# A change to a kernel

A Trainium2 kernel in raw Bass. Each change is traced through the code before it is run; then its result is given, and at the end why.

## The inputs

From the reference program:

~~~python
kernel_name = 'mk_cond_seq_d1_seqx_r4_0988b1'
~~~

The reference program's inputs, by name, type and shape:

~~~text
x: float32 [8, 512, 256]
itok_B_6_14: int32 [8]
L0_cond_ln_g: float32 [256]
L0_cond_ln_b: float32 [256]
L0_cond_subj_emb: float32 [32, 64]
L0_cond_hyp_w1: float32 [64, 128]
L0_cond_hyp_b1: float32 [128]
L0_cond_hyp_w2: float32 [128, 128]
L0_cond_hyp_b2: float32 [128]
L0_cond_sty_w1: float32 [128, 64]
L0_cond_sty_b1: float32 [64]
L0_cond_sty_w2: float32 [64, 512]
L0_cond_sty_b2: float32 [512]
L0_cond_router_w: float32 [256, 8]
L0_cond_exp_w1: float32 [8, 256, 1024]
L0_cond_exp_b1: float32 [8, 1024]
L0_cond_exp_w2: float32 [8, 1024, 256]
L0_cond_exp_b2: float32 [8, 256]
~~~

## The kernel

This version passes the check below. Parts that the changes do not touch are left out, as marked.

~~~python
from contextlib import ExitStack
import concourse.bass as bass
from concourse import mybir
F32 = mybir.dt.float32
F16 = mybir.dt.float16
I32 = mybir.dt.int32
ALU = mybir.AluOpType
ACT = mybir.ActivationFunctionType
AX_X = mybir.AxisListType.X
P = 128
B, T, D = 8, 512, 256
E, FF = 8, 1024
NSUBJ, SE, SH = 32, 64, 128
N = B * T
KD = D // P
FC = FF // P
JB = T // P
NJ = N // P
BP = 4
EP = 32
PARTS = ((0, BP * JB), (BP * JB, NJ))
NBLK = E * NJ
NH = NBLK // P
TILES = (2 * N + E * (P - 1)) // P
ROWS = N + P + 8
HROW = D + E
WSCALE = 64.0
LN_EPS, T_EPS = 1e-5, 1e-8
UNIT = 2 * FF
UNITS = 2 * E
CHUNK = 512
NSLOT = 8
NHG = 4
NQ = UNIT // CHUNK
FIRST = [(0, 0), (0, 2), (0, 1), (0, 3), (1, 0), (1, 1), (1, 2), (1, 3)]
CHUNKS = 2 * E * (UNIT // CHUNK)
# ... lines 37 to 40 left out
P_SW2 = P_SW1 + SH // 2
P_RW = P_SW2 + 2 * D
P_SUBJ = P_RW + KD * EP
P_END = P_SUBJ + SE
C_ID, C_SLOT, C_NEGT, C_SLOTCOL, C_Q, C_DJ, C_DESC, C_TOK2, C_T1024 = 0, 128, 256, 328, 400, 401, 405, 413, 415
C_KEY = C_T1024 + 72
C_LAST = C_KEY + E
C_EPS = C_LAST + NH * E
C_END = C_EPS + 2
def moe_kernel(nc, x, ids, exp_w1, exp_w2, exp_b2, params, consts, consts16, out):
    h_dram = nc.dram_tensor("h_rows", (ROWS, HROW), F32).ap()
    x_v = x.rearrange("b (p j) d -> b p (j d)", j=JB)
    out_v = out[0:N, :].rearrange("(b p j) d -> b p (j d)", b=B, j=JB)
    h_v = h_dram[0:N, 0:D].rearrange("(b p j) d -> b p j d", b=B, j=JB)
# ... lines 55 to 57 left out
    with ExitStack() as ctx:
        def sb(name, shape, dt=F32):
            return ctx.enter_context(nc.sbuf_tensor(name, shape, dt))
        def sem(name):
            return ctx.enter_context(nc.semaphore(name))
# ... lines 63 to 67 left out
        BT = JB * D
# ... lines 69 to 73 left out
        d1, d2, oh1, tm, ex, comb = (wlo32[:, T0 + i * NBLK:T0 + (i + 1) * NBLK] for i in range(6))
        ge = wlo32[:, T0 + 6 * NBLK:T0 + 6 * NBLK + 72 * E]
        sums = wlo32[:, T0 + 9 * NBLK:T0 + 10 * NBLK]
        lgT = [wlo32[:, T0 + 10 * NBLK + i * T:T0 + 10 * NBLK + (i + 1) * T] for i in range(2)]
        stage = sb("stage", [P, NSLOT, CHUNK])
        cst = sb("cst", [P, C_END])
        c16 = sb("c16", [P, 5 * P], F16)
        par_ = sb("par", [P, P_END])
        zero = sb("zero", [P, HROW])
        hid32 = sb("hid32", [P, 2, FF])
        hidhi = sb("hidhi", [P, 2, FF], F16)
        hidlo = sb("hidlo", [P, 2, FF], F16)
        b2row = sb("b2row", [P, E * D])
# ... lines 87 to 104 left out
        tmv = sb("tmv", [P, B * KD, 2])
        tnv = sb("tnv", [P, 8, B * KD])
        hA = sb("hA", [P, B * KD])
        hB = sb("hB", [P, B * KD])
        m8 = sb("m8", [P, 6, NJ])
        selh = sb("selh", [P, NBLK], F16)
        selp = sb("selp", [P, NBLK + 1], F16)
        dsel = sb("dsel", [P, NBLK], F16)
        ne = sb("ne", [P, 12, E])
        nei = sb("nei", [P, 6, E], I32)
        adj = sb("adj", [P, 3, NH])
        ca16 = sb("ca16", [P, NH], F16)
        stcol = sb("stcol", [P, 2 * NH])
        table = sb("table", [P, NH, P + 2], F16)
        rtile = sb("rtile", [P, 2 + 72 + 8], I32)
        etile = sb("etile", [P, 2 + 72 + 8], I32)
        rkf = sb("rkf", [P, 72])
# ... lines 122 to 124 left out
        rj = sb("rj", [P, 2])
        held_gp = sb("held_gp", [1, 2])
        held_ve = sb("held_ve", [1, 1])
        banks = [ctx.enter_context(nc.psum_tensor(f"bank{i}", [P, 512], F32)) for i in range(8)]
# ... lines 129 to 133 left out
        bk_cnt = banks[1]
        bk_pre = banks[2]
        bk_col = banks[3]
        bk_hid = banks[0:2]
        bk_y = banks[2:4]
        bk_g = banks[4]
        bk_tab = banks[6]
        ident = cst[:, C_ID:C_ID + P]
        slotrow = cst[:, C_SLOT:C_SLOT + P]
        desc = cst[:, C_DESC:C_DESC + E]
        qcol = cst[:, C_Q:C_Q + 1]
        upto, ones16, before16, shift16, cross16 = (c16[:, i * P:(i + 1) * P] for i in range(5))
        vcol = par_[:, 0:VEC]
        hw1 = par_[0:SE, P_HW1:P_HW1 + SH]
        hw2 = par_[:, P_HW2:P_HW2 + SH]
        sw1 = par_[:, P_SW1:P_SW1 + SH // 2]
        sw2 = par_[0:SH // 2, P_SW2:P_SW2 + 2 * D]
        rw = par_[:, P_RW:P_RW + KD * EP]
# ... lines 152 to 161 left out
        s_nrm, s_xn, s_tr, s_mc, s_h2 = (sem("token_norm_ready"), sem("x_normalised"), sem("x_transposed"),
                                         sem("modulation_ready"), sem("h_modulated"))
        s_lgt, s_lgs = sem("logits_by_expert"), sem("logits_by_expert_copied")
        s_back, s_log, s_hrow, s_hst = sem("h_rows_transposed"), sem("logits_done"), sem("h_rows_copied"), sem("h_rows_stored")
        s_v, s_gp = sem("vector_chain"), sem("combine_chain")
        s_d, s_exp, s_sum, s_rec = sem("logits_less_max"), sem("router_exp"), sem("combine_sums_ready"), sem("combine_reciprocals_ready")
        s_sel, s_cnt, s_ord, s_perm = sem("selection_ready"), sem("counts_done"), sem("expert_order_ready"), sem("selection_permuted")
        s_ds, s_ccol, s_ca, s_col, s_dp = (sem("selection_steps_ready"), sem("block_counts_done"), sem("block_counts_padded"),
                                           sem("block_starts_done"), sem("prefix_done"))
        s_comb, s_combst = sem("combine_ready"), sem("combine_stored")
        s_whi, s_wlo = sem("w_hi_ready"), sem("w_lo_ready")
        s_rk, s_et = sem("tile_rank_steps"), sem("tile_experts_ready")
        s_step, s_tab, s_tok = sem("slot_steps_ready"), sem("slot_table_done"), sem("slot_tokens_ready")
        s_gh = [sem(f"rows_gathered{i}") for i in range(NHG)]
        s_gt, s_hi, s_lo = sem("tile_transposed"), sem("tile_hi_ready"), sem("tile_lo_ready")
        s_hm, s_relu, s_split = sem("hidden_products"), sem("hidden_relu"), sem("hidden_split")
        s_ym, s_ys, s_yo = sem("y_products"), sem("y_biased"), sem("y_gated")
        s_gate, s_sc = sem("gates_ready"), sem("y_scattered")
        s_held = [sem("gather_waits_carried"), sem("scatter_waits_carried")]
        s_dv = sem("vector_tile_chain")
        def expert_numbers(engine, ap):
            return nc.values_load_multi_w_load_instructions(
                ap, engines=[engine.engine], min_val=0, max_val=E - 1,
                skip_runtime_bounds_check_because="ranks and numbers of the E experts")[1]
        w_bytes = [w[:, :].bitcast(mybir.dt.uint8) for w in (whi, wlo)]
        def weights(w, e, at, n):
            if isinstance(e, int):
                return (whi, wlo)[w][:, e * (2 * UNIT) + at:e * (2 * UNIT) + at + n]
            return w_bytes[w][:, bass.ds(e * (4 * UNIT) + 2 * at, 2 * n)].bitcast(F16)
        def chunk_at(i):
            return FIRST[i] if i < len(FIRST) else (i // NQ, i % NQ)
        def chunks_of(t):
            if t < 3:
                return range(4 + 2 * t, 6 + 2 * t)
            return range(7 + t, min(8 + t, CHUNKS))
        def store_gates(engine, b):
            engine.dma_start(comb_v[b], comb[:, b * JB * E:(b + 1) * JB * E].rearrange("p (j e) -> p j e", e=E)).then_inc(s_combst, 16)
        block = ctx.enter_context(nc.Block())
        @block.sync
        def _(sp_):
            def load_x(b):
                sp_.dma_start(xs[b], x_v[b]).then_inc(s_x[b], 16)
# ... lines 204 to 206 left out
            for b in range(2, B):
                load_x(b)
            sp_.dma_start(c16[:, :], consts16).then_inc(s_cst16, 16)
            for b in range(B):
                sp_.dma_start(out_v[b], x_v[b]).then_inc(s_init, 16)
            sp_.dma_start(b2row[:, :], exp_b2.rearrange("e d -> (e d)").partition_broadcast(P)).then_inc(s_b2, 16)
            for b in range(B):
                sp_.wait_ge(s_hrow, 2 * b + 2)
                sp_.dma_start(h_v[b], hrow[b].rearrange("p (j d) -> p j d", j=JB)).then_inc(s_hst, 16)
            sp_.wait_ge(s_comb, 1)
            for b in range(BP):
                store_gates(sp_, b)
            sp_.wait_ge(s_ord, 1)
            order = expert_numbers(sp_, nei[0:1, 2, :])
            def load_chunk(i):
# ... lines 222 to 239 left out
        def _(gp):
            gp.memset(zero[:, :], 0.0).then_inc(s_zero, 1)
            def normalise(b):
                gp.wait_ge(s_nrm, b // 2 + 1)
                for j in range(JB):
                    at = b * JB + j
                    ins = gp.tensor_scalar(xs[b][:, j * D:(j + 1) * D], xs[b][:, j * D:(j + 1) * D],
                                           lnv[:, 1, at:at + 1], lnv[:, 2, at:at + 1], ALU.mult, ALU.add)
                ins.then_inc(s_xn, 1)
            for b in range(B):
                normalise(b)
            held = [0]
            def link(ins):
                held[0] += 1
                ins.then_inc(s_gp, 1)
                gp.wait_ge(s_gp, held[0])
            def combine(part, j0, j1):
# ... lines 257 to 260 left out
                gp.wait_ge(s_exp, part + 1)
                gp.wait_ge(s_sel, part + 1)
                link(gp.tensor_tensor(ex3, ex3, chosen3, ALU.mult))
                link(gp.tensor_tensor(half, ex3[:, :, 0:4], ex3[:, :, 4:8], ALU.add))
                link(gp.tensor_tensor(quarter, half[:, :, 0:2], half[:, :, 2:4], ALU.add))
                gp.tensor_tensor(m8[:, 4, j0:j1].unsqueeze(2), quarter[:, :, 0:1], quarter[:, :, 1:2], ALU.add).then_inc(s_sum, 1)
                gp.wait_ge(s_rec, part + 1)
                gp.tensor_tensor(comb3, ex3, m8[:, 5, j0:j1].unsqueeze(2).broadcast_to([P, n, E]), ALU.mult).then_inc(s_comb, 1)
            for part in range(2):
                combine(part, *PARTS[part])
            def carry(t, kind):
                if t > 0:
                    gp.wait_ge(s_held[kind], t)
                gp.tensor_tensor(held_gp[:, kind:kind + 1], zero[0:1, 0:1], zero[0:1, 0:1], ALU.add).then_inc(s_held[kind], 1)
            def gather(t):
                gp.wait_ge(s_tok, t + 1)
                if t >= NHG:
                    gp.wait_ge(s_gate, t - NHG + 1)
                carry(t, 0)
                gp.indirect_dma_start(out=hg[:, t % NHG, :], out_offset=None, in_=h_dram,
                                      in_offset=bass.IndirectOffsetOnAxis(ap=tok[:, t:t + 1], axis=0)).then_inc(s_gh[t % NHG], 16)
            def scatter(t):
                if t > 0:
                    gp.wait_ge(s_sc, t * 16)
                gp.wait_ge(s_yo, t + 1)
                carry(t, 1)
                gp.indirect_dma_start(out=out, out_offset=bass.IndirectOffsetOnAxis(ap=tok[:, t:t + 1], axis=0),
                                      in_=yout[:, t % 2, :], in_offset=None, compute_op=ALU.add).then_inc(s_sc, 16)
            gp.wait_ge(s_zero, 1)
            gp.wait_ge(s_hst, 16 * B)
# ... lines 291 to 302 left out
        def _(act):
            act.dma_start(cst[:, :], consts).then_inc(s_cst, 16)
            act.dma_start(idi[:, :], ids.partition_broadcast(NSUBJ)).then_inc(s_ids, 16)
            act.wait_ge(s_cst, 16)
# ... lines 307 to 312 left out
            S = nc.scalar.activation
            def deviation(i):
                act.wait_ge(s_lnv, i + 1)
                at = slice(2 * i * JB, (2 * i + 2) * JB)
                S(lnv[:, 0, at], mv[:, at, 1], ACT.Sqrt, bias=cst[:, C_EPS:C_EPS + 1]).then_inc(s_sd, 1)
            def time_deviation(i):
                act.wait_ge(s_tst, i + 1)
                for k in range(KD):
                    at = slice(2 * i * KD + k, (2 * i + 2) * KD, KD)
                    ins = S(tnv[:, 7, at], tmv[:, at, 1], ACT.Sqrt, bias=cst[:, C_EPS + 1:C_EPS + 2], scale=g2[:, k:k + 1])
                ins.then_inc(s_tsd, 1)
# ... lines 324 to 343 left out
            def modulate(b):
                act.wait_ge(s_tr, 2 * b + 2)
                act.wait_ge(s_mc, b // 2 + 1)
                for k in range(KD):
                    at = b * KD + k
                    S(hT[b][:, k * T:(k + 1) * T], bk_T[at % 5][:, :], ACT.Identity, bias=hB[:, at:at + 1], scale=hA[:, at:at + 1]).then_inc(s_h2, 1)
            def half_rows(b, g):
                act.wait_ge(s_back, 2 * b + g + 1)
                S(hrow[b][:, g * 512:(g + 1) * 512], bk_back[g][:, :], ACT.Copy).then_inc(s_hrow, 1)
            def copy_logits(part):
                act.wait_ge(s_lgt, BP * (part + 1))
                S(lgT[part], bk_log[part][:, 0:T], ACT.Copy).then_inc(s_lgs, 1)
            def router_exp(part, j0, j1):
                act.wait_ge(s_d, part + 1)
                S(ex[:, j0 * E:j1 * E], d1[:, j0 * E:j1 * E], ACT.Exp).then_inc(s_exp, 1)
# ... lines 359 to 394 left out
            def w_hi(i):
                u, q = chunk_at(i)
                act.wait_ge(s_w[i % NSLOT], 16 * (i // NSLOT + 1))
                S(whi[:, u * UNIT + q * CHUNK:u * UNIT + (q + 1) * CHUNK], stage[:, i % NSLOT, :], ACT.Copy, scale=WSCALE).then_inc(s_whi, 1)
            def relu(t, par, half, e):
                act.wait_ge(s_hm, 2 * t + half + 1)
                for c in range(4 * half, 4 * half + 4):
                    ins = S(hid32[:, par, c * P:(c + 1) * P], bk_hid[half][:, (c - 4 * half) * P:(c - 4 * half + 1) * P],
                            ACT.Relu, bias=vcol[:, bass.ds(e * FC + c, 1)], scale=1.0 / WSCALE)
                ins.then_inc(s_relu, 1)
            def tile_hi(t, par):
                act.wait_ge(s_gt, t + 1)
                S(hThi[:, par, :], bk_g[:, 0:D], ACT.Copy).then_inc(s_hi, 1)
            def gate_y(t, par):
                act.wait_ge(s_ys, t + 1)
                if t >= 2:
                    act.wait_ge(s_sc, t * 16 - 16)
                S(yout[:, par, :], ysum[:, par, :], ACT.Copy, scale=gates[:, t:t + 1]).then_inc(s_yo, 1)
            act.wait_ge(s_ord, 1)
            first = expert_numbers(act, nei[0:1, 2, 0:1])
            for i in range(4):
# ... lines 416 to 434 left out
        def _(pe):
            MM = nc.tensor.matmul
            zero16 = zero[:, :].bitcast(F16)
            def warm(n, bank=0):
                for _ in range(n):
                    MM(bk_warm[bank][:, 256:512], zero16[:, 0:P], zero16[:, 0:256], start=True, stop=True)
# ... lines 441 to 449 left out
            def logits(b):
                pe.wait_ge(s_h2, 2 * b + 2 if b < BP else max(2 * b + 2, 12))
                i = b % BP
                for k in range(KD):
                    ins = MM(bk_log[b // BP][EP * i:EP * i + EP, 0:T], rw[:, k * EP:(k + 1) * EP], hT[b][:, k * T:(k + 1) * T],
                             start=(k == 0), stop=(k == KD - 1), tile_position=(0, EP * i))
                ins.then_inc(s_lgt, 1)
            def logits_of_tokens(part):
                pe.wait_ge(s_lgs, part + 1)
                for j in range(JB):
                    ins = nc.tensor.transpose(bk_log[part][:, j * P:(j + 1) * P], lgT[part][:, j * P:(j + 1) * P], ident)
                ins.then_inc(s_log, 1)
# ... lines 462 to 472 left out
            pe.wait_ge(s_hot, 1)
            MM(bk_small[0:SE, 0:B], subj, onehot[:, 1, :], start=True, stop=True).then_inc(s_sty_pe, 1)
            warm(3)
            pe.wait_ge(s_sty_a, 1)
            MM(bk_small[:, B:2 * B], hw1, sT[0:SE, 0, :], start=True, stop=True).then_inc(s_sty_pe, 1)
            warm(3)
            pe.wait_ge(s_sty_a, 2)
            MM(bk_small[:, 2 * B:3 * B], hw2, sT[:, 1, :], start=True, stop=True).then_inc(s_sty_pe, 1)
            warm(3)
            pe.wait_ge(s_sty_a, 3)
            MM(bk_small[0:SH // 2, 3 * B:4 * B], sw1, sT[:, 2, :], start=True, stop=True).then_inc(s_sty_pe, 1)
            warm(3)
            pe.wait_ge(s_sty_a, 4)
# ... lines 486 to 530 left out
            for b in range(5, B):
                for g in range(2):
                    back(b, g)
            pe.wait_ge(s_cst16, 16)
            pe.wait_ge(s_sel, 2)
            MM(bk_cnt[:, 0:NBLK], ones16, selh[:, :], start=True, stop=True).then_inc(s_cnt, 1)
            warm(20, 1)
            pe.wait_ge(s_perm, 1)
            for h in range(NH):
                ins = MM(bk_col[:, h:h + 1], selp[:, 1 + h * P:1 + (h + 1) * P], ones16[:, 0:1], start=True, stop=True)
            ins.then_inc(s_ccol, 1)
            pe.wait_ge(s_ds, 1)
            for h in range(NH):
                ins = MM(bk_pre[:, h * P:(h + 1) * P], dsel[:, h * P:(h + 1) * P], upto, start=True, stop=True)
            ins.then_inc(s_dp, 1)
            pe.wait_ge(s_ca, 1)
            MM(bk_col[:, 4:5], before16, ca16[:, 0:1], start=True, stop=True)
            MM(bk_col[:, 5:6], ones16, ca16[:, 0:1], start=True, stop=False)
            MM(bk_col[:, 5:6], before16, ca16[:, 1:2], start=False, stop=True)
            MM(bk_col[:, 6:7], shift16, ca16[:, 0:1], start=True, stop=True)
            MM(bk_col[:, 7:8], cross16, ca16[:, 0:1], start=True, stop=False)
            MM(bk_col[:, 7:8], shift16, ca16[:, 1:2], start=False, stop=True).then_inc(s_col, 1)
            def slot_table(t, par):
                pe.wait_ge(s_step, t + 1)
                if t > 0:
                    pe.wait_ge(s_tok, t)
                for h in range(NH):
                    ins = MM(bk_tab[:, 0:P + 2], step16[:, par, h, :], table[:, h, :], start=(h == 0), stop=(h == NH - 1))
                ins.then_inc(s_tab, 1)
            def tile_transpose(t):
                pe.wait_ge(s_gh[t % NHG], 16 * (t // NHG + 1))
                for k in range(KD):
                    ins = nc.tensor.transpose(bk_g[:, k * P:(k + 1) * P], hg[:, t % NHG, k * P:(k + 1) * P], ident)
                ins.then_inc(s_gt, 1)
# ... lines 565 to 626 left out
                def tile(u):
                    return u if 0 <= u < TILES else None
# ... lines 629 to 643 left out
        def _(ve):
            links = [0]
            def mark(ins):
                links[0] += 1
                ins.then_inc(s_v, 1)
                return links[0]
            def link(ins):
                ve.wait_ge(s_v, mark(ins))
            V = nc.vector
            ve.wait_ge(s_ids, 16)
            V.tensor_copy(onehot[:, 0, :], idi[:, :]).then_inc(s_v, 1)
            links[0] += 1
            ve.wait_ge(s_cst, 16)
            ve.wait_ge(s_v, links[0])
            V.tensor_scalar(onehot[:, 1, :], onehot[:, 0, :], cst[0:NSUBJ, C_Q:C_Q + 1], None, ALU.is_equal).then_inc(s_hot, 1)
            V.memset(selp[:, 0:1], 0.0)
            V.tensor_copy(table[:, :, P:P + 2], cst[:, C_DJ:C_DJ + 2 * NH].rearrange("p (h c) -> p h c", h=NH))
            V.memset(rtile[:, :], 0)
            link(V.memset(etile[:, :], 0))
            g_k, b_k = vcol[:, V_LNG:V_LNG + KD], vcol[:, V_LNB:V_LNB + KD]
            g_bk, b_bk = (a.unsqueeze(1).broadcast_to([P, 2, KD]) for a in (g_k, b_k))
            def stats(b, j0=0, j1=JB):
                if j0 == 0:
                    ve.wait_ge(s_x[b], 16)
                for j in range(j0, j1):
                    ins = V.bn_stats(bns[:, b * JB + j, :], xs[b][:, j * D:(j + 1) * D])
                return mark(ins)
            def moments(i, done):
                ve.wait_ge(s_v, done)
                ve.memset(held_ve[:, :], 0.0)
                for at in range(2 * i * JB, (2 * i + 2) * JB):
                    ins = V.bn_aggr(mv[:, at, :], bns[:, at, :])
                ins.then_inc(s_lnv, 1)
            def inverse(i):
                at = slice(2 * i * JB, (2 * i + 2) * JB)
                ve.wait_ge(s_sd, i + 1)
                return mark(V.reciprocal(lnv[:, 1, at], lnv[:, 0, at]))
            def shift(i, done):
                at = slice(2 * i * JB, (2 * i + 2) * JB)
                ve.wait_ge(s_v, done)
                V.scalar_tensor_tensor(out=lnv[:, 2, at], in0=mv[:, at, 0], scalar=-1.0, in1=lnv[:, 1, at],
                                       op0=ALU.mult, op1=ALU.mult).then_inc(s_nrm, 1)
            def time_stats(b, k):
                ve.wait_ge(s_tr, b * KD + k + 1)
                return mark(V.bn_stats(tns[:, b * KD + k, :], bk_T[(b * KD + k) % 5][:, :]))
            def time_moments(i, done):
                ve.wait_ge(s_v, done)
                ve.memset(held_ve[:, :], 0.0)
                for at in range(2 * i * KD, (2 * i + 2) * KD):
                    ins = V.bn_aggr(tmv[:, at, :], tns[:, at, :])
                ins.then_inc(s_tst, 1)
            def cols(r, i):
                return tnv[:, r, 2 * i * KD:(2 * i + 2) * KD]
            def pairs(a):
                return a.rearrange("p (b k) -> p b k", k=KD)
            def mean_gained(i):
                ve.wait_ge(s_tst, i + 1)
                return mark(V.tensor_tensor(pairs(cols(1, i)), pairs(tmv[:, 2 * i * KD:(2 * i + 2) * KD, 0]), g_bk, ALU.mult))
            def mean_of_h(i, done):
                ve.wait_ge(s_v, done)
                return mark(V.tensor_tensor(pairs(cols(3, i)), pairs(cols(1, i)), b_bk, ALU.add))
            def less_mean(i, done):
                V.tensor_tensor(pairs(cols(2, i)), pairs(gam[:, 2 * i * KD:(2 * i + 2) * KD]), g_bk, ALU.mult)
                ve.wait_ge(s_v, done)
                return mark(V.tensor_tensor(pairs(cols(5, i)), b_bk, pairs(cols(3, i)), ALU.subtract))
            def less_mean_gam(i, done):
                ve.wait_ge(s_v, done)
                return mark(V.tensor_tensor(cols(6, i), cols(5, i), gam[:, 2 * i * KD:(2 * i + 2) * KD], ALU.mult))
            def time_inverse(i):
                ve.wait_ge(s_tsd, i + 1)
                return mark(V.reciprocal(cols(4, i), cols(7, i)))
            def scales(i, done):
                ve.wait_ge(s_v, done)
                V.tensor_tensor(hA[:, 2 * i * KD:(2 * i + 2) * KD], cols(4, i), cols(2, i), ALU.mult)
                return mark(V.tensor_tensor(cols(0, i), cols(4, i), cols(6, i), ALU.mult))
            def shifts(i, done):
                at = slice(2 * i * KD, (2 * i + 2) * KD)
                ve.wait_ge(s_v, done)
                V.tensor_tensor(hB[:, at], cols(0, i), bet[:, at], ALU.add).then_inc(s_mc, 1)
            def select(part, j0, j1):
                n = j1 - j0
                def over(i):
                    return m8[:, i, j0:j1].unsqueeze(2).broadcast_to([P, n, E])
                ve.wait_ge(s_log, part + 1)
                desc_b = desc.unsqueeze(1).broadcast_to([P, n, E])
                lg4 = bk_log[part][:, 0:T].rearrange("p (j b e) -> p b j e", b=BP, e=EP)[:, :, :, 0:E]
                d1_, d2_, oh1_ = (a[:, j0 * E:j1 * E] for a in (d1, d2, oh1))
                d13, d23, oh13, tm3 = (a[:, j0 * E:j1 * E].rearrange("p (j e) -> p j e", e=E) for a in (d1, d2, oh1, tm))
                m04 = m8[:, 0, j0:j1].rearrange("p (b j) -> p b j", b=BP)
                link(V.tensor_reduce(m04, lg4, AX_X, ALU.max))
                V.tensor_tensor(d1_.rearrange("p (b j e) -> p b j e", b=BP, e=E), lg4, m04.unsqueeze(3).broadcast_to([P, BP, JB, E]),
                                ALU.subtract).then_inc(s_d, 1)
                ve.wait_ge(s_d, part + 1)
                link(V.scalar_tensor_tensor(out=tm3, in0=d13, scalar=0.0, in1=desc_b, op0=ALU.is_ge, op1=ALU.mult))
                link(V.tensor_reduce(m8[:, 1, j0:j1], tm3, AX_X, ALU.max))
                link(V.tensor_tensor(oh13, desc_b, over(1), ALU.is_equal))
                link(V.scalar_tensor_tensor(out=d2_, in0=oh1_, scalar=-3e38, in1=d1_, op0=ALU.mult, op1=ALU.add))
                link(V.tensor_reduce(m8[:, 2, j0:j1], d23, AX_X, ALU.max))
                if part == 1:
                    reciprocal(0, *PARTS[0])
                link(V.tensor_tensor(tm3, d23, over(2), ALU.is_ge))
                link(V.tensor_tensor(d23, tm3, desc_b, ALU.mult))
                link(V.tensor_reduce(m8[:, 3, j0:j1], d23, AX_X, ALU.max))
                link(V.tensor_tensor(tm3, desc_b, over(3), ALU.is_equal))
                V.tensor_tensor(selh[:, :].rearrange("p (e j) -> p j e", e=E)[:, j0:j1, :], tm3, oh13, ALU.add).then_inc(s_sel, 1)
            def reciprocal(part, j0, j1):
                ve.wait_ge(s_sum, part + 1)
                V.reciprocal(m8[:, 5, j0:j1], m8[:, 4, j0:j1]).then_inc(s_rec, 1)
            ve.wait_ge(s_par, 16)
            V.tensor_tensor(g2[:, :], g_k, g_k, ALU.mult).then_inc(s_g2, 1)
            stats(0)
            moments(0, stats(1))
# ... lines 756 to 760 left out
            ve.wait_ge(s_sty_a, 8)
            V.scalar_tensor_tensor(out=sp[:, 0, :], in0=gam[:, :], scalar=-1.0, in1=gam[:, :], op0=ALU.mult, op1=ALU.min).then_inc(s_sty_v, 1)
            moments(1, last)
            stats(4, 0, 2)
            ve.wait_ge(s_exp1, 1)
            V.tensor_scalar(sp[:, 2, :], sp[:, 1, :], 1.0, None, ALU.add).then_inc(s_u1, 1)
            stats(4, 2, 3)
            ve.wait_ge(s_u1, 1)
            n = mark(V.tensor_scalar(sp[:, 4, :], sp[:, 2, :], -1.0, None, ALU.add))
            stats(4, 3, 4)
            ve.wait_ge(s_v, n)
            V.tensor_scalar(sp[:, 5, :], sp[:, 4, :], 0.0, None, ALU.is_equal)
            n = mark(V.tensor_scalar(sp[:, 0, :], sp[:, 4, :], 1e-30, None, ALU.max))
            time_stats(0, 0)
            ve.wait_ge(s_v, n)
            n = mark(V.reciprocal(sp[:, 4, :], sp[:, 0, :]))
            time_stats(0, 1)
            ve.wait_ge(s_v, n)
            ve.wait_ge(s_ln1, 1)
            n = mark(V.tensor_tensor(sp[:, 0, :], sp[:, 3, :], sp[:, 4, :], ALU.mult))
            stats(5, 0, 1)
            ve.wait_ge(s_v, n)
            n = mark(V.tensor_tensor(sp[:, 4, :], sp[:, 0, :], sp[:, 5, :], ALU.add))
            nr = inverse(1)
            time_stats(1, 0)
            ve.wait_ge(s_v, n)
            n = mark(V.tensor_tensor(sp[:, 0, :], sp[:, 4, :], sp[:, 1, :], ALU.mult))
            shift(1, nr)
            last = time_stats(1, 1)
            ve.wait_ge(s_v, n)
            n = mark(V.scalar_tensor_tensor(out=sp[:, 4, :], in0=gam[:, :], scalar=0.0, in1=sp[:, 0, :], op0=ALU.max, op1=ALU.add))
            time_moments(0, last)
            ve.wait_ge(s_v, n)
            gam_done = mark(V.tensor_scalar(gam[:, :], sp[:, 4, :], T_EPS, None, ALU.add))
            n = mean_gained(0)
            stats(5, 1, 2)
            n = mean_of_h(0, n)
            ve.wait_ge(s_v, gam_done)
            n = less_mean(0, n)
            stats(5, 2, 3)
# ... lines 801 to 832 left out
                    last = time_stats(b, k)
            time_moments(3, last)
            less_mean_gam(3, less_mean(3, mean_of_h(3, mean_gained(3))))
            shifts(3, scales(3, time_inverse(3)))
            select(0, *PARTS[0])
            select(1, *PARTS[1])
            ve.wait_ge(s_cnt, 1)
            link(V.tensor_reduce(ne[:, 0, :], bk_cnt[:, 0:NBLK].rearrange("p (e j) -> p e j", e=E), AX_X, ALU.add))
            link(V.scalar_tensor_tensor(out=ne[:, 1, :], in0=ne[:, 0, :], scalar=float(E), in1=cst[:, C_KEY:C_KEY + E], op0=ALU.mult, op1=ALU.add))
            link(V.max(ne[:, 2, :], ne[:, 1, :]))
            V.tensor_copy(nei[:, 0, :], ne[:, 2, :])
            link(V.tensor_scalar(nei[:, 4, :], ne[:, 2, :], float(E * (P - 1)), None, ALU.add))
            V.tensor_single_scalar(nei[:, 1, :], nei[:, 0, :], E - 1, ALU.bitwise_and)
            V.tensor_single_scalar(nei[:, 3, :], nei[:, 0, :], -E, ALU.bitwise_and)
            link(V.tensor_single_scalar(nei[:, 5, :], nei[:, 4, :], -E * P, ALU.bitwise_and))
            V.tensor_single_scalar(nei[:, 2, :], nei[:, 1, :], E - 1, ALU.bitwise_xor).then_inc(s_ord, 1)
            link(V.tensor_tensor(ne[:, 5, :], nei[:, 5, :], nei[:, 3, :], ALU.subtract))
            for h in range(NH):
                ins = V.tensor_tensor_reduce(ne[:, 6 + h, :], ne[:, 5, :], cst[:, C_LAST + h * E:C_LAST + (h + 1) * E], 1.0, 0.0,
                                             ALU.mult, ALU.add, adj[:, 0, h:h + 1])
            link(ins)
            reciprocal(1, *PARTS[1])
            ve.wait_ge(s_ord, 1)
            order = expert_numbers(ve, nei[0:1, 2, :])
            for k in range(E):
                ins = V.tensor_copy(selp[:, 1 + k * NJ:1 + (k + 1) * NJ], selh[:, bass.ds(order[k] * NJ, NJ)])
            ins.then_inc(s_perm, 1)
            ve.wait_ge(s_perm, 1)
            V.tensor_tensor(dsel[:, :], selp[:, 1:NBLK + 1], selp[:, 0:NBLK], ALU.subtract).then_inc(s_ds, 1)
            ve.wait_ge(s_ccol, 1)
            V.tensor_tensor(ca16[:, :], bk_col[:, 0:NH], adj[:, 0, :], ALU.add).then_inc(s_ca, 1)
            ve.wait_ge(s_col, 1)
            link(V.tensor_copy(stcol[:, :], bk_col[:, 4:8]))
            ve.wait_ge(s_dp, 1)
            def slot_steps(t, par):
                for h in range(NH):
                    ins = V.tensor_scalar(step16[:, par, h, :], slotrow, stcol[:, h:h + 1], cst[:, C_NEGT + t:C_NEGT + t + 1],
                                          ALU.subtract, ALU.is_ge)
                ins.then_inc(s_step, 1)
            for h in range(NH):
                ins = V.tensor_scalar(table[:, h, 0:P], bk_pre[:, h * P:(h + 1) * P], stcol[:, NH + h:NH + h + 1], None, ALU.add)
            link(ins)
            slot_steps(0, 0)
            slot_steps(1, 1)
            def tokens_compare(t):
                ve.wait_ge(s_tab, t + 1)
                V.tensor_scalar(junk[:, :], bk_tab[:, 0:P], cst[:, C_SLOTCOL + t:C_SLOTCOL + t + 1], None, ALU.is_le).then_inc(s_dv, 1)
                V.tensor_tensor_reduce(rj[:, :], bk_tab[:, P:P + 2], cst[:, C_TOK2:C_TOK2 + 2], 1.0, 0.0,
                                       ALU.mult, ALU.add, rt[:, t % 2, 1:2]).then_inc(s_dv, 1)
            def tokens_count(par, done):
                ve.wait_ge(s_dv, done)
                V.tensor_reduce(rt[:, par, 0:1], junk[:, :], AX_X, ALU.add).then_inc(s_dv, 1)
            def tokens_place(par, done):
                ve.wait_ge(s_dv, done)
                V.tensor_scalar(rt[:, par, 2:3], rt[:, par, 0:1], float(P), qcol, ALU.is_ge, ALU.mult)
                V.scalar_tensor_tensor(out=rt[:, par, 3:4], in0=rt[:, par, 0:1], scalar=float(JB), in1=rt[:, par, 1:2],
                                       op0=ALU.mult, op1=ALU.add).then_inc(s_dv, 1)
            def tokens_index(t, par, done):
                ve.wait_ge(s_dv, done)
                V.tensor_tensor(tok[:, t:t + 1], rt[:, par, 2:3], rt[:, par, 3:4], ALU.add).then_inc(s_tok, 1)
            def gate(t, e):
                V.tensor_copy(gates[:, t:t + 1], hg[:, t % NHG, bass.ds(e + D, 1)]).then_inc(s_gate, 1)
            def w_lo(i):
                u, q = chunk_at(i)
                at = slice(u * UNIT + q * CHUNK, u * UNIT + (q + 1) * CHUNK)
                ve.wait_ge(s_whi, i + 1)
                V.scalar_tensor_tensor(out=wlo[:, at], in0=stage[:, i % NSLOT, :], scalar=WSCALE, in1=whi[:, at],
                                       op0=ALU.mult, op1=ALU.subtract).then_inc(s_wlo, 1)
            def tile_lo(t, par):
                ve.wait_ge(s_hi, t + 1)
                V.tensor_tensor(hTlo[:, par, :], bk_g[:, 0:D], hThi[:, par, :], ALU.subtract).then_inc(s_lo, 1)
            def split_hi(t, par, half):
                ve.wait_ge(s_relu, 2 * t + half + 1)
                a, b = half * 512, half * 512 + 512
                V.tensor_copy(hidhi[:, par, a:b], hid32[:, par, a:b]).then_inc(s_dv, 1)
            def split_lo(par, half, done):
                a, b = half * 512, half * 512 + 512
                ve.wait_ge(s_dv, done)
                V.tensor_tensor(hidlo[:, par, a:b], hid32[:, par, a:b], hidhi[:, par, a:b], ALU.subtract).then_inc(s_split, 1)
            def bias_y(t, par, e):
                ve.wait_ge(s_ym, 2 * t + 2)
                V.scalar_tensor_tensor(out=ysum[:, par, :], in0=bk_y[par][:, 0:D], scalar=1.0 / WSCALE,
                                       in1=b2row[:, bass.ds(e * D, D)], op0=ALU.mult, op1=ALU.add).then_inc(s_ys, 1)
            ge3 = ge.rearrange("p (t e) -> p t e", e=E)
            def rank_starts():
                link(V.tensor_copy(ne[:, 4, :], nei[:, 5, :]))
                link(V.tensor_tensor_scan(ne[:, 8, :], zero[:, 0:E], ne[:, 4, :], 0.0, ALU.add, ALU.add))
                V.tensor_copy(ne[:, 10, :], nei[:, 2, :])
                link(V.tensor_tensor(ne[:, 9, :], ne[:, 8, :], ne[:, 4, :], ALU.subtract))
                V.tensor_copy(ne[:, 11, 0:1], ne[:, 10, 0:1])
                link(V.tensor_tensor(ne[:, 11, 1:E], ne[:, 10, 1:E], ne[:, 10, 0:E - 1], ALU.subtract))
            def ranks_begun():
                t1024 = cst[:, C_T1024:C_T1024 + 72].unsqueeze(2).broadcast_to([P, 72, E])
                V.tensor_tensor(ge3, t1024, ne[:, 9, :].unsqueeze(1).broadcast_to([P, 72, E]), ALU.is_ge).then_inc(s_rk, 1)
            def rank_of_tiles():
                ve.wait_ge(s_rk, 1)
                V.tensor_reduce(rkf[:, :], ge3, AX_X, ALU.add).then_inc(s_rk, 1)
            def expert_steps():
                ve.wait_ge(s_rk, 2)
                V.tensor_scalar(rtile[:, 2:74], rkf[:, :], -1.0, None, ALU.add)
                V.tensor_tensor(ge3, ge3, ne[:, 11, :].unsqueeze(1).broadcast_to([P, 72, E]), ALU.mult).then_inc(s_rk, 1)
            def expert_of_tiles():
                ve.wait_ge(s_rk, 3)
                V.tensor_reduce(rkf[:, :], ge3, AX_X, ALU.add).then_inc(s_rk, 1)
            def tile_experts():
                ve.wait_ge(s_rk, 4)
                V.tensor_copy(etile[:, 2:74], rkf[:, :]).then_inc(s_et, 1)
            def lookup(t, at):
                tokens_compare(t)
                tokens_count(t % 2, at + 2)
                tokens_place(t % 2, at + 3)
                tokens_index(t, t % 2, at + 4)
                return at + 4
            at = lookup(0, 0)
            slot_steps(2, 0)
            at = lookup(1, at)
            slot_steps(3, 1)
            w_lo(0)
            w_lo(1)
            at = lookup(2, at)
            tile_lo(0, 0)
            w_lo(2)
            w_lo(3)
            slot_steps(4, 0)
            ve.wait_ge(s_b2, 16)
            es = [order[0]] * 6
            for t in range(TILES):
                if t >= 8 and t % 4 == 0:
                    if t == 8:
                        ve.wait_ge(s_et, 1)
                    es = expert_numbers(ve, etile[0:1, t:t + 6])
                par, other = t % 2, 1 - t % 2
# ... lines 965 to 1010 left out
def constants():
# ... lines 1012 to 1016 left out
    t = np.arange(72)
    c[:, C_NEGT:C_NEGT + 72] = -P * t
    c[:, C_SLOTCOL:C_SLOTCOL + 72] = P * t + q[:, None]
    c[:, C_Q] = q
    pair = np.arange(NBLK)
    for i, v in enumerate((pair % NJ // JB, pair % JB)):
        step = np.diff(v, prepend=0)
        for h in range(NH):
            c[:, C_DJ + 2 * h + i] = step[h * P:(h + 1) * P]
    c[:, C_DESC:C_DESC + E] = E - np.arange(E)
    c[:, C_TOK2] = T
    c[:, C_TOK2 + 1] = 1
    c[:, C_T1024:C_T1024 + 72] = E * P * t
    c[:, C_KEY:C_KEY + E] = E - 1 - np.arange(E)
    for k in range(E):
        at = k * NJ + NJ - 1
        c[at % P, C_LAST + at // P * E + k] = 1 / E
    c[:, C_EPS], c[:, C_EPS + 1] = LN_EPS, T_EPS
    c16 = np.zeros((P, 5 * P), np.float16)
    c16[:, 0:P] = q[:, None] <= q
    c16[:, P:2 * P] = 1
    c16[:, 2 * P:3 * P] = q[:, None] < q
    c16[:, 3 * P:4 * P] = q[:, None] == q - 1
    c16[P - 1, 4 * P] = 1
    return c, c16
def parameters(a):
    import numpy as np
    p = np.zeros((P, P_END), np.float32)
    def put(at, m):
        p[:m.shape[0], at:at + m.shape[1]] = m
    def down(v):
        return v.reshape(-1, min(P, v.size)).T
    put(0, down(a["exp_b1"]))
    for at, n in ((V_LNG, "ln_g"), (V_LNB, "ln_b"), (V_HB1, "hyp_b1"), (V_HB2, "hyp_b2"), (V_SB1, "sty_b1"), (V_SB2, "sty_b2"),
                  ):
        put(at, down(a[n]))
    for at, n in ((P_HW1, "hyp_w1"), (P_HW2, "hyp_w2"), (P_SW1, "sty_w1"), (P_SW2, "sty_w2"), (P_SUBJ, "subj_emb")):
        put(at, a[n])
    for k in range(KD):
        put(P_RW + k * EP, a["router_w"][k * P:(k + 1) * P])
    return p
def kernel(**inputs):
# ... lines 1059 to 1066 left out
    for name in ("x", "itok_B_6_14", "exp_w1", "exp_w2", "exp_b2", "params", "consts", "consts16"):
        arrays[f"in_{name}"] = a[name]
        args.append(nc.dram_tensor(f"in_{name}", a[name].shape, mybir.dt.from_np(a[name].dtype), kind="ExternalInput").ap())
    args.append(nc.dram_tensor("out_rows", (ROWS, D), F32, kind="ExternalOutput").ap())
# ... lines 1071 to 1074 left out
~~~

## The check

Each version is built for the chip and then run in the instruction-level simulator with its race detector on. The run must end, and the outputs must be finite and agree with the reference within bounds. A version can fail by a data race, a semaphore race, a deadlock, NaN or inf, wrong values, a read of memory that it has not written, or a refusal by the build. The simulator fills memory that was never written with NaN and refuses most reads of bytes that still belong to an earlier tile. The race detector takes semaphore waits and drains, with what follows from them, as order. Queue order serves between TensorE's matmuls and transposes, except in the row-tile case below; on another engine it does not order a compute instruction's write after an earlier compute instruction's read, whatever the distance. It also counts as data races, when nothing orders them, two engines on one PSUM bank and 32-partition quadrant, reads included; two matmuls from different row tiles of one tiling mode into one bank and quadrant; and two Pool instructions in which different Q7 cores both read or both write the same 16 partitions, the cores being counted from each operand's start partition. A wait on an engine's compute instruction covers its earlier compute instructions. Most reads of SBUF or PSUM bytes last written under another tensor's name are refused, padding included.

## Change 1, to the kernel above

~~~diff
--- before.py
+++ after.py
@@ -44,8 +44,9 @@
 P_END = P_SUBJ + SE
 C_ID, C_SLOT, C_NEGT, C_SLOTCOL, C_Q, C_DJ, C_DESC, C_TOK2, C_T1024 = 0, 128, 256, 328, 400, 401, 405, 413, 415
 C_KEY = C_T1024 + 72
-C_LAST = C_KEY + E
-C_EPS = C_LAST + NH * E
+C_OF = C_KEY + E
+C_FIRST = C_OF + NH * E
+C_EPS = C_FIRST + NH * E
 C_END = C_EPS + 2
 def moe_kernel(nc, x, ids, exp_w1, exp_w2, exp_b2, params, consts, consts16, out):
     h_dram = nc.dram_tensor("h_rows", (ROWS, HROW), F32).ap()
@@ -77,7 +78,7 @@
         lgT = [wlo32[:, T0 + 10 * NBLK + i * T:T0 + 10 * NBLK + (i + 1) * T] for i in range(2)]
         stage = sb("stage", [P, NSLOT, CHUNK])
         cst = sb("cst", [P, C_END])
-        c16 = sb("c16", [P, 5 * P], F16)
+        c16 = sb("c16", [P, 4 * P], F16)
         par_ = sb("par", [P, P_END])
         zero = sb("zero", [P, HROW])
         hid32 = sb("hid32", [P, 2, FF])
@@ -108,11 +109,12 @@
         hB = sb("hB", [P, B * KD])
         m8 = sb("m8", [P, 6, NJ])
         selh = sb("selh", [P, NBLK], F16)
-        selp = sb("selp", [P, NBLK + 1], F16)
         dsel = sb("dsel", [P, NBLK], F16)
         ne = sb("ne", [P, 12, E])
-        nei = sb("nei", [P, 6, E], I32)
-        adj = sb("adj", [P, 3, NH])
+        nei = sb("nei", [P, 8, E], I32)
+        ee = sb("ee", [P, 5, E, E])
+        es8 = sb("es8", [P, 8, E])
+        scol = sb("scol", [P, 2 * NH])
         ca16 = sb("ca16", [P, NH], F16)
         stcol = sb("stcol", [P, 2 * NH])
         table = sb("table", [P, NH, P + 2], F16)
@@ -142,7 +144,7 @@
         slotrow = cst[:, C_SLOT:C_SLOT + P]
         desc = cst[:, C_DESC:C_DESC + E]
         qcol = cst[:, C_Q:C_Q + 1]
-        upto, ones16, before16, shift16, cross16 = (c16[:, i * P:(i + 1) * P] for i in range(5))
+        upto, ones16, before16, shift16 = (c16[:, i * P:(i + 1) * P] for i in range(4))
         vcol = par_[:, 0:VEC]
         hw1 = par_[0:SE, P_HW1:P_HW1 + SH]
         hw2 = par_[:, P_HW2:P_HW2 + SH]
@@ -165,12 +167,13 @@
         s_back, s_log, s_hrow, s_hst = sem("h_rows_transposed"), sem("logits_done"), sem("h_rows_copied"), sem("h_rows_stored")
         s_v, s_gp = sem("vector_chain"), sem("combine_chain")
         s_d, s_exp, s_sum, s_rec = sem("logits_less_max"), sem("router_exp"), sem("combine_sums_ready"), sem("combine_reciprocals_ready")
-        s_sel, s_cnt, s_ord, s_perm = sem("selection_ready"), sem("counts_done"), sem("expert_order_ready"), sem("selection_permuted")
-        s_ds, s_ccol, s_ca, s_col, s_dp = (sem("selection_steps_ready"), sem("block_counts_done"), sem("block_counts_padded"),
-                                           sem("block_starts_done"), sem("prefix_done"))
+        s_sel, s_cnt, s_ord = sem("selection_ready"), sem("counts_done"), sem("expert_order_ready")
+        s_ds, s_ccol, s_ca, s_col, s_dp = (sem("selection_steps_ready"), sem("block_counts_done"), sem("block_counts_copied"),
+                                           sem("block_prefixes_done"), sem("prefix_done"))
         s_comb, s_combst = sem("combine_ready"), sem("combine_stored")
         s_whi, s_wlo = sem("w_hi_ready"), sem("w_lo_ready")
         s_rk, s_et = sem("tile_rank_steps"), sem("tile_experts_ready")
+        s_tbl = sem("slot_differences_ready")
         s_step, s_tab, s_tok = sem("slot_steps_ready"), sem("slot_table_done"), sem("slot_tokens_ready")
         s_gh = [sem(f"rows_gathered{i}") for i in range(NHG)]
         s_gt, s_hi, s_lo = sem("tile_transposed"), sem("tile_hi_ready"), sem("tile_lo_ready")
@@ -534,23 +537,22 @@
             pe.wait_ge(s_cst16, 16)
             pe.wait_ge(s_sel, 2)
             MM(bk_cnt[:, 0:NBLK], ones16, selh[:, :], start=True, stop=True).then_inc(s_cnt, 1)
-            warm(20, 1)
-            pe.wait_ge(s_perm, 1)
             for h in range(NH):
-                ins = MM(bk_col[:, h:h + 1], selp[:, 1 + h * P:1 + (h + 1) * P], ones16[:, 0:1], start=True, stop=True)
+                ins = MM(bk_col[:, h:h + 1], selh[:, h * P:(h + 1) * P], ones16[:, 0:1], start=True, stop=True)
             ins.then_inc(s_ccol, 1)
+            pe.wait_ge(s_ca, 1)
+            for h in range(NH):
+                MM(bk_col[:, 4 + h:5 + h], before16, ca16[:, h:h + 1], start=True, stop=True)
+                ins = MM(bk_col[:, 6 + h:7 + h], shift16, ca16[:, h:h + 1], start=True, stop=True)
+            ins.then_inc(s_col, 1)
+            warm(10, 1)
             pe.wait_ge(s_ds, 1)
             for h in range(NH):
                 ins = MM(bk_pre[:, h * P:(h + 1) * P], dsel[:, h * P:(h + 1) * P], upto, start=True, stop=True)
             ins.then_inc(s_dp, 1)
-            pe.wait_ge(s_ca, 1)
-            MM(bk_col[:, 4:5], before16, ca16[:, 0:1], start=True, stop=True)
-            MM(bk_col[:, 5:6], ones16, ca16[:, 0:1], start=True, stop=False)
-            MM(bk_col[:, 5:6], before16, ca16[:, 1:2], start=False, stop=True)
-            MM(bk_col[:, 6:7], shift16, ca16[:, 0:1], start=True, stop=True)
-            MM(bk_col[:, 7:8], cross16, ca16[:, 0:1], start=True, stop=False)
-            MM(bk_col[:, 7:8], shift16, ca16[:, 1:2], start=False, stop=True).then_inc(s_col, 1)
             def slot_table(t, par):
+                if t == 0:
+                    pe.wait_ge(s_tbl, 1)
                 pe.wait_ge(s_step, t + 1)
                 if t > 0:
                     pe.wait_ge(s_tok, t)
@@ -656,7 +658,6 @@
             ve.wait_ge(s_cst, 16)
             ve.wait_ge(s_v, links[0])
             V.tensor_scalar(onehot[:, 1, :], onehot[:, 0, :], cst[0:NSUBJ, C_Q:C_Q + 1], None, ALU.is_equal).then_inc(s_hot, 1)
-            V.memset(selp[:, 0:1], 0.0)
             V.tensor_copy(table[:, :, P:P + 2], cst[:, C_DJ:C_DJ + 2 * NH].rearrange("p (h c) -> p h c", h=NH))
             V.memset(rtile[:, :], 0)
             link(V.memset(etile[:, :], 0))
@@ -836,48 +837,86 @@
             shifts(3, scales(3, time_inverse(3)))
             select(0, *PARTS[0])
             select(1, *PARTS[1])
+            sel3 = selh[:, :].rearrange("p (e j) -> p e j", e=E)
+            dsel3 = dsel[:, :].rearrange("p (e j) -> p e j", e=E)
+            ve.wait_ge(s_sel, 2)
+            V.tensor_tensor(dsel3[:, :, 1:NJ], sel3[:, :, 1:NJ], sel3[:, :, 0:NJ - 1], ALU.subtract)
+            cnt, key, keys, less, padcnt, rank, start, gap = (es8[:, i, :] for i in range(8))
+            above, starts, prev, last_of, gap_of = (ee[:, i, :, :] for i in range(5))
+            def by_row(a):
+                return a.unsqueeze(2).broadcast_to([P, E, E])
+            def by_column(a):
+                return a.unsqueeze(1).broadcast_to([P, E, E])
             ve.wait_ge(s_cnt, 1)
-            link(V.tensor_reduce(ne[:, 0, :], bk_cnt[:, 0:NBLK].rearrange("p (e j) -> p e j", e=E), AX_X, ALU.add))
-            link(V.scalar_tensor_tensor(out=ne[:, 1, :], in0=ne[:, 0, :], scalar=float(E), in1=cst[:, C_KEY:C_KEY + E], op0=ALU.mult, op1=ALU.add))
-            link(V.max(ne[:, 2, :], ne[:, 1, :]))
-            V.tensor_copy(nei[:, 0, :], ne[:, 2, :])
-            link(V.tensor_scalar(nei[:, 4, :], ne[:, 2, :], float(E * (P - 1)), None, ALU.add))
-            V.tensor_single_scalar(nei[:, 1, :], nei[:, 0, :], E - 1, ALU.bitwise_and)
-            V.tensor_single_scalar(nei[:, 3, :], nei[:, 0, :], -E, ALU.bitwise_and)
-            link(V.tensor_single_scalar(nei[:, 5, :], nei[:, 4, :], -E * P, ALU.bitwise_and))
+            cnt3 = bk_cnt[:, 0:NBLK].rearrange("p (e j) -> p e j", e=E)
+            link(V.tensor_reduce(cnt, cnt3, AX_X, ALU.add))
+            n = mark(V.scalar_tensor_tensor(out=key, in0=cnt, scalar=float(E), in1=cst[:, C_KEY:C_KEY + E], op0=ALU.mult, op1=ALU.add))
+            n_less = mark(V.tensor_tensor(less, cnt3[:, :, NJ - 1], cnt, ALU.subtract))
+            ve.wait_ge(s_ccol, 1)
+            V.tensor_copy(ca16[:, :], bk_col[:, 0:NH]).then_inc(s_ca, 1)
+            ve.wait_ge(s_v, n)
+            n_max = mark(V.max(keys, key))
+            n_above = mark(V.tensor_tensor(above, by_column(key), by_row(key), ALU.is_gt))
+            n_up = mark(V.tensor_scalar(nei[:, 4, :], key, float(E * (P - 1)), None, ALU.add))
+            ve.wait_ge(s_v, n_max)
+            n_int = mark(V.tensor_copy(nei[:, 0, :], keys))
+            ve.wait_ge(s_v, n_above)
+            n_rank = mark(V.tensor_reduce(rank, above, AX_X, ALU.add))
+            ve.wait_ge(s_v, n_up)
+            n_pad = mark(V.tensor_single_scalar(nei[:, 5, :], nei[:, 4, :], -E * P, ALU.bitwise_and))
+            ve.wait_ge(s_v, n_int)
+            n_low = mark(V.tensor_single_scalar(nei[:, 1, :], nei[:, 0, :], E - 1, ALU.bitwise_and))
+            ve.wait_ge(s_v, n_pad)
+            n_starts = mark(V.tensor_tensor(starts, above, by_column(nei[:, 5, :]), ALU.mult))
+            ve.wait_ge(s_v, n_rank)
+            n_prev = mark(V.scalar_tensor_tensor(out=prev, in0=by_column(rank), scalar=1.0, in1=by_row(rank), op0=ALU.add, op1=ALU.is_equal))
+            ve.wait_ge(s_v, n_low)
             V.tensor_single_scalar(nei[:, 2, :], nei[:, 1, :], E - 1, ALU.bitwise_xor).then_inc(s_ord, 1)
-            link(V.tensor_tensor(ne[:, 5, :], nei[:, 5, :], nei[:, 3, :], ALU.subtract))
+            ve.wait_ge(s_v, n_starts)
+            n_start = mark(V.tensor_reduce(start, starts, AX_X, ALU.add))
+            ve.wait_ge(s_v, n_prev)
+            n_last = mark(V.tensor_tensor(last_of, prev, by_column(sel3[:, :, NJ - 1]), ALU.mult))
+            ve.wait_ge(s_v, n_less)
+            n_pc = mark(V.scalar_tensor_tensor(out=padcnt, in0=nei[:, 5, :], scalar=1.0 / E, in1=less, op0=ALU.mult, op1=ALU.add))
+            ve.wait_ge(s_v, n_start)
             for h in range(NH):
-                ins = V.tensor_tensor_reduce(ne[:, 6 + h, :], ne[:, 5, :], cst[:, C_LAST + h * E:C_LAST + (h + 1) * E], 1.0, 0.0,
-                                             ALU.mult, ALU.add, adj[:, 0, h:h + 1])
-            link(ins)
+                ins = V.tensor_tensor_reduce(ne[:, 6 + h, :], start, cst[:, C_OF + h * E:C_OF + (h + 1) * E], 1.0, 0.0,
+                                             ALU.mult, ALU.add, scol[:, h:h + 1])
+            n_of = mark(ins)
+            ve.wait_ge(s_v, n_last)
+            n = mark(V.tensor_reduce(gap, last_of, AX_X, ALU.add))
+            ve.wait_ge(s_v, n_pc)
+            n_gap = mark(V.tensor_tensor(gap_of, prev, by_column(padcnt), ALU.mult))
+            ve.wait_ge(s_v, n)
+            V.tensor_tensor(dsel3[:, :, 0], sel3[:, :, 0], gap, ALU.subtract).then_inc(s_ds, 1)
             reciprocal(1, *PARTS[1])
-            ve.wait_ge(s_ord, 1)
-            order = expert_numbers(ve, nei[0:1, 2, :])
-            for k in range(E):
-                ins = V.tensor_copy(selp[:, 1 + k * NJ:1 + (k + 1) * NJ], selh[:, bass.ds(order[k] * NJ, NJ)])
-            ins.then_inc(s_perm, 1)
-            ve.wait_ge(s_perm, 1)
-            V.tensor_tensor(dsel[:, :], selp[:, 1:NBLK + 1], selp[:, 0:NBLK], ALU.subtract).then_inc(s_ds, 1)
-            ve.wait_ge(s_ccol, 1)
-            V.tensor_tensor(ca16[:, :], bk_col[:, 0:NH], adj[:, 0, :], ALU.add).then_inc(s_ca, 1)
             ve.wait_ge(s_col, 1)
-            link(V.tensor_copy(stcol[:, :], bk_col[:, 4:8]))
-            ve.wait_ge(s_dp, 1)
+            ve.wait_ge(s_v, n_of)
+            n_st = mark(V.tensor_tensor(stcol[:, 0:NH], bk_col[:, 4:4 + NH], scol[:, 0:NH], ALU.add))
+            ve.wait_ge(s_v, n_gap)
+            n = mark(V.tensor_reduce(ne[:, 5, :], gap_of, AX_X, ALU.add))
+            ve.wait_ge(s_v, n_st)
             def slot_steps(t, par):
                 for h in range(NH):
                     ins = V.tensor_scalar(step16[:, par, h, :], slotrow, stcol[:, h:h + 1], cst[:, C_NEGT + t:C_NEGT + t + 1],
                                           ALU.subtract, ALU.is_ge)
                 ins.then_inc(s_step, 1)
+            slot_steps(0, 0)
+            ve.wait_ge(s_v, n)
+            for h in range(NH):
+                ins = V.tensor_tensor_reduce(ne[:, 6 + h, :], ne[:, 5, :], cst[:, C_FIRST + h * E:C_FIRST + (h + 1) * E], 1.0, 0.0,
+                                             ALU.mult, ALU.add, scol[:, NH + h:NH + h + 1])
+            link(ins)
+            link(V.tensor_tensor(stcol[:, NH:2 * NH], bk_col[:, 4 + NH:4 + 2 * NH], scol[:, NH:2 * NH], ALU.add))
+            ve.wait_ge(s_dp, 1)
             for h in range(NH):
                 ins = V.tensor_scalar(table[:, h, 0:P], bk_pre[:, h * P:(h + 1) * P], stcol[:, NH + h:NH + h + 1], None, ALU.add)
-            link(ins)
-            slot_steps(0, 0)
+            ins.then_inc(s_tbl, 1)
             slot_steps(1, 1)
             def tokens_compare(t):
                 ve.wait_ge(s_tab, t + 1)
                 V.tensor_scalar(junk[:, :], bk_tab[:, 0:P], cst[:, C_SLOTCOL + t:C_SLOTCOL + t + 1], None, ALU.is_le).then_inc(s_dv, 1)
-                V.tensor_tensor_reduce(rj[:, :], bk_tab[:, P:P + 2], cst[:, C_TOK2:C_TOK2 + 2], 1.0, 0.0,
+                V.tensor_tensor_reduce(rj[:, :], bk_tab[:, P:P + 2], cst[:, C_TOK2:C_TOK2 + 2], 1.0, float((B - 1) * T + JB - 1),
                                        ALU.mult, ALU.add, rt[:, t % 2, 1:2]).then_inc(s_dv, 1)
             def tokens_count(par, done):
                 ve.wait_ge(s_dv, done)
@@ -915,7 +954,9 @@
                                        in1=b2row[:, bass.ds(e * D, D)], op0=ALU.mult, op1=ALU.add).then_inc(s_ys, 1)
             ge3 = ge.rearrange("p (t e) -> p t e", e=E)
             def rank_starts():
-                link(V.tensor_copy(ne[:, 4, :], nei[:, 5, :]))
+                link(V.tensor_scalar(nei[:, 6, :], keys, float(E * (P - 1)), None, ALU.add))
+                link(V.tensor_single_scalar(nei[:, 7, :], nei[:, 6, :], -E * P, ALU.bitwise_and))
+                link(V.tensor_copy(ne[:, 4, :], nei[:, 7, :]))
                 link(V.tensor_tensor_scan(ne[:, 8, :], zero[:, 0:E], ne[:, 4, :], 0.0, ALU.add, ALU.add))
                 V.tensor_copy(ne[:, 10, :], nei[:, 2, :])
                 link(V.tensor_tensor(ne[:, 9, :], ne[:, 8, :], ne[:, 4, :], ALU.subtract))
@@ -947,6 +988,7 @@
             slot_steps(2, 0)
             at = lookup(1, at)
             slot_steps(3, 1)
+            first = expert_numbers(ve, nei[0:1, 2, 0:1])
             w_lo(0)
             w_lo(1)
             at = lookup(2, at)
@@ -955,7 +997,7 @@
             w_lo(3)
             slot_steps(4, 0)
             ve.wait_ge(s_b2, 16)
-            es = [order[0]] * 6
+            es = [first[0]] * 6
             for t in range(TILES):
                 if t >= 8 and t % 4 == 0:
                     if t == 8:
@@ -1020,7 +1062,7 @@
     c[:, C_Q] = q
     pair = np.arange(NBLK)
     for i, v in enumerate((pair % NJ // JB, pair % JB)):
-        step = np.diff(v, prepend=0)
+        step = np.diff(v, prepend=v[-1])
         for h in range(NH):
             c[:, C_DJ + 2 * h + i] = step[h * P:(h + 1) * P]
     c[:, C_DESC:C_DESC + E] = E - np.arange(E)
@@ -1028,16 +1070,18 @@
     c[:, C_TOK2 + 1] = 1
     c[:, C_T1024:C_T1024 + 72] = E * P * t
     c[:, C_KEY:C_KEY + E] = E - 1 - np.arange(E)
-    for k in range(E):
-        at = k * NJ + NJ - 1
-        c[at % P, C_LAST + at // P * E + k] = 1 / E
+    for h in range(NH):
+        of = (h * P + q) // NJ
+        c[q, C_OF + h * E + of] = 1 / E
+        first = q % NJ == 0
+        c[q[first], C_FIRST + h * E + of[first]] = 1
     c[:, C_EPS], c[:, C_EPS + 1] = LN_EPS, T_EPS
-    c16 = np.zeros((P, 5 * P), np.float16)
+    c16 = np.zeros((P, 4 * P), np.float16)
     c16[:, 0:P] = q[:, None] <= q
     c16[:, P:2 * P] = 1
-    c16[:, 2 * P:3 * P] = q[:, None] < q
-    c16[:, 3 * P:4 * P] = q[:, None] == q - 1
-    c16[P - 1, 4 * P] = 1
+    same = q[:, None] // NJ == q // NJ
+    c16[:, 2 * P:3 * P] = same & (q[:, None] < q)
+    c16[:, 3 * P:4 * P] = same & (q[:, None] == q - 1)
     return c, c16
 def parameters(a):
     import numpy as np
~~~

### Trace

1. Hunks in order.
 - Constants: `C_LAST` gives way to `C_OF` and `C_FIRST`, NH*E = 16 columns each. `c16` shrinks from 5P to 4P.
 - Buffers: `selp` and `adj` go. `ee` [P,5,8,8], `es8` [P,8,8] and `scol` [P,4] arrive, and `nei` grows to 8 rows.
 - Semaphores: `s_perm` goes, `s_tbl` arrives.
 - TensorE: block counts come from `selh` directly, the prefixes in bank 3 are four single matmuls, the warm-up, `warm(20, 1)` before and `warm(10, 1)` now, moves after them, and `slot_table(0)` waits on `s_tbl`.
 - VectorE: the permuting copies are replaced by rank arithmetic in original expert order. `dsel`, `stcol` and `table` come from it.
 - `tokens_compare` gets an initial value, `rank_starts` computes padded sorted counts, and `first` replaces `order`.
 - `constants()`: the DJ wrap, `C_OF`, `C_FIRST` and the masked `before16`/`shift16` change.

2. Sizes. NJ = 32, NBLK = 256, NH = 2, so each half holds four experts of 32 blocks. Added bytes per partition: ee 1280, es8 256, scol 16, nei 64, cst 64. Removed: selp 514, c16 256, adj 24. Net growth is near 0.9 KiB; the full total cannot be formed. `cst` and `consts` both follow C_END, and `c16` is 4P in both printed places.

3. Rank arithmetic. `above[e,f] = key[f] > key[e]`, since `by_column` indexes the last axis. Keys are 8*cnt + 7 - e, so no ties; `rank` matches the descending order of `V.max`. `nei[5]` is (8*cnt + tie + 1016) & -1024 = 8 * padded count. `start[e]` sums it over the experts above, and C_OF with 1/E divides by 8. The block's row picks `of = (h*P+q)//NJ`: 0..3 for h=0, 4..7 for h=1. The counts are replicated on all partitions by `ones16`, so every partition holds every expert's start. Start columns are right.

4. Prefixes. The matmul computes lhsT.T @ rhs. `before16[k,m]` is same expert and k<m, giving counts of earlier blocks in the expert; `shift16` gives the previous block's count and 0 for the first of an expert. Columns 4,5 are prefixes and 6,7 shifts, as `bk_col[:, 4:4 + NH]` and `bk_col[:, 4 + NH:4 + 2 * NH]` read them. Each column is one `start=True` matmul. The Trainium skill's PSUM page says that flag clears bits over the bank but not data; nothing accumulates here, so no partial sum is lost.

5. Telescoping across experts. The first block of the expert ranked r needs the preceding expert's last block. `prev[e,f]` is rank[f]+1 == rank[e]. `gap` is that block's selection, subtracted in `dsel3[:, :, 0]`. `padcnt` = padded - cnt + last block count, selected into `ne[:,5]` and placed only where q%32 == 0. A table row is C_i(q) - C_prev(q) + N_prev + pad, and the sum of started rows is C_i(q) + start_i. For rank 0 both terms are 0. An empty expert has padcnt 0 and its steps fire together with the next expert's. Magnitudes stay within a few hundred, exact in fp16.

6. Do the token columns start correctly? Every expert's first block now has steps (-7, -3). For later experts that cancels the preceding last block (7, 3). For rank 0 it leaves -7*512 - 3 = -3587; `float((B - 1) * T + JB - 1)` is 3587. This works if that argument seeds the reduction once, as its place before `op0, op1` and the zero used elsewhere suggest. The Trainium skill does not describe the argument. Padding slots land at 512 + 3584 + 3 + q = 4099 + q, at most 4226, below ROWS 4232.

7. VectorE read-after-write, since issue order does not serve. `cnt` is linked; `key` waits n; `keys`, `above` and `nei[4]` are waited by n_max, n_above and n_up. `starts` needs above (n_above) and nei[5] (n_pad); `prev` needs n_rank; `last_of` needs n_prev; `padcnt` needs n_less and n_pad; `gap` n_last, `gap_of` n_pc, `dsel3[:, :, 0]` n. `n` is rebound, but each waiter stands before the next binding. `stcol[:, 0:NH]` waits s_col and n_of; slot_steps(0) waits n_st; the C_FIRST reduction waits n for `ne[:,5]`. The rewrite of `ne[:,6+h]` follows the wait on n_of. Both later stages use `link`.

8. The removed `ve.wait_ge(s_ord, 1)`: does the register load of `nei[0:1, 2, 0:1]` read an unordered write? `nei[2]` is written before the instruction marked n_start, and `ve.wait_ge(s_v, n_start)` covers earlier VectorE work. `rank_starts` is covered by the same wait. `keys` is likewise settled.

9. TensorE against VectorE. `dsel` is written in two pieces, and `s_ds` sits on the later one, covering both. `ca16` is copied after `s_ccol`; bank 3 is written again only after `s_ca`, so that read is over. VectorE reads columns 4..7 after `s_col`. Bank 2 is written after `s_ds` and read after `s_dp`. `table` is complete at `s_tbl`, which `slot_table(0)` waits for, and the earlier copy of columns P:P+2 is covered too. Bank 3 as `bk_y[1]` comes after the slot table and so after both reads.

10. Two bank questions rest on left-out lines. The moved `warm(10, 1)` runs while VectorE reads bank 3; if `bk_warm[1]` were bank 3 it would collide. Before, it overlapped reads of bank 1, which excludes only that bank. Banks 5 and 7 have no printed use in the tile phase. The second: `bk_col` is now written after `s_sel` 2 and no longer after `s_perm`, which followed the wait in `reciprocal(1)`. If ACT's last `half_rows` still read bank 3 it would collide. Where `bk_back` lies is left out. No printed line establishes either conflict.

11. Deadlock walk. `s_cnt` and `s_ccol` come from TensorE without VectorE's help; VectorE then gives `s_ca`, TensorE gives `s_col`, passes the warm matmuls and waits for `s_ds`. VectorE gives `s_ds` before waiting on `s_col`, `s_sum` 2 or `s_dp`. `reciprocal(1)` needs GpSimd's second sum; its first part's `s_rec` came inside `select(1)`. `s_tbl` needs `s_dp`, which needs `s_ds`. No cycle.

12. Operands. `less` and `dsel3` use one PSUM input or none, GpSimd touches no new PSUM, and narrow outputs go to SBUF only. Mixed int32 and fp32 inputs in `starts` and `padcnt` are converted on load, as the VectorE page says of integer operands. The remaining uses of `order[0]` printed on VectorE became `first[0]`.

13. Forecast: the arithmetic telescopes and the waits cover each new read. The riskiest new access is VectorE's read of bank 3 columns 4..7, closed against its writer by `ve.wait_ge(s_col, 1)`; the hidden bank assignments are the remaining doubt. A pass is expected.

Verdict before the run: it passes the check (chance of passing: 77 in 100).

### Result

The version passed the check. It also gave the right result on a Trainium2 chip.

## Why change 1 passed

A near version failed with a data race:

~~~text
RaceCondition: Single-core race (core 0)
READ(selh) without proper synchronization with prior op WRITE(selh) which is DVE instruction #190, but this READ is only synchronized with DVE instructions through #189.
Prior Instruction I-19128 : DVE TensorTensor wait:S[vector_chain]>=91 out=[dt.float16@selh_set+16:[[256, 128], [1, 16], [32, 8]]] in=[dt.float32@wlo_set+13184:[[16384, 128], [1, 128]], dt.float32@wlo_set+12928:[[16384, 128], [1, 128]]] op=AluOpType.add  update:S[selection_ready]++1
[cut]
~~~

From that version to this one:

~~~diff
--- before.py
+++ after.py
@@ -840,4 +840,5 @@
             sel3 = selh[:, :].rearrange("p (e j) -> p e j", e=E)
             dsel3 = dsel[:, :].rearrange("p (e j) -> p e j", e=E)
+            ve.wait_ge(s_sel, 2)
             V.tensor_tensor(dsel3[:, :, 1:NJ], sel3[:, :, 1:NJ], sel3[:, :, 0:NJ - 1], ALU.subtract)
             cnt, key, keys, less, padcnt, rank, start, gap = (es8[:, i, :] for i in range(8))
~~~

The weakest place is the first new VectorE instruction: `V.tensor_tensor(dsel3[:, :, 1:NJ], sel3[:, :, 1:NJ], ...)`. It reads `selh` directly behind `select(1, *PARTS[1])`, whose last instruction writes `selh` and increments only `s_sel`, so no `s_v` wait covers it. `ve.wait_ge(s_sel, 2)` waits for both parts' writes.

The near version differs only by lacking that line. Its message names the earlier write: offset 16 in `selh`, update `selection_ready`, which is part 1 of `select`. It says that the read was synchronized only through DVE #189, one short of #190. The reader is cut off, but the added line holds back VectorE alone, and VectorE's other printed reads of `selh` stand behind `ve.wait_ge(s_cnt, 1)`; so it is this `dsel3` subtraction.

The kernel before the change read `selh` on VectorE only after `ve.wait_ge(s_cnt, 1)`. TensorE gives `s_cnt` after `pe.wait_ge(s_sel, 2)`, so the order followed from that. The new read stands ahead of the `s_cnt` wait.

The deciding rule is in the message and on the Trainium skill's VectorE page: back-to-back VectorE instructions are not ordered for a read after a write, and stale reads were measured on trn2. The near version on a chip: not run.

The trace in hindsight. The forecast was right, and no step misleads it. Step 11 is false as worded where it says that `s_cnt` and `s_ccol` come without VectorE's help: TensorE gives both after `pe.wait_ge(s_sel, 2)`, which VectorE's `select` satisfies. The walk still has no cycle. The deciding place was missed, though. Step 1 does not list the added `ve.wait_ge(s_sel, 2)`, and step 7, which goes through the VectorE read-after-writes, starts at `cnt` and omits the first `dsel3` read of `selh`. Step 13 names bank 3 columns 4..7 as the riskiest access instead.

Recounted and holding: net growth 886 bytes, the seed 3587, the padding rows 4099 to 4226 below 4232.

Step 10 rested on left-out lines (`bk_warm`, `bk_back`), and step 6 guessed the meaning of the seed argument. The passing run reported no bank conflict and right values, which settles these doubts for this program.

To carry over. When a change moves a VectorE read ahead of a cross-engine wait, check whether that wait was what ordered the read after VectorE's own earlier write, and which semaphore the writer increments; a chain semaphore that the writer does not increment, waited at a count reached before it, does not cover it.
